# A change to a kernel

A Trainium2 kernel in raw Bass. Each change is traced through the code before it is run; then its result is given, and at the end why.

## The inputs

From the reference program:

~~~python
kernel_name = 'mk_prb_d1_jaxref_r8_bd8a87'
~~~

The reference program's inputs, by name, type and shape:

~~~text
L0_attn_x: float32 [8, 512, 128]
L0_attn_W1q: float32 [128, 128]
L0_attn_b1q: float32 [128]
L0_attn_W2q: float32 [128, 128]
L0_attn_b2q: float32 [128]
L0_attn_W1k: float32 [128, 128]
L0_attn_b1k: float32 [128]
L0_attn_W2k: float32 [128, 128]
L0_attn_b2k: float32 [128]
L0_attn_W1v: float32 [128, 128]
L0_attn_b1v: float32 [128]
L0_attn_W2v: float32 [128, 128]
L0_attn_b2v: float32 [128]
L0_attn_ln_w: float32 [128]
L0_attn_ln_b: float32 [128]
L0_ffn_Ws1: float32 [128, 512]
L0_ffn_bs1: float32 [512]
L0_ffn_Ws2: float32 [256, 128]
L0_ffn_bs2: float32 [128]
L0_ffn_We1: float32 [12, 128, 768]
L0_ffn_be1: float32 [12, 768]
L0_ffn_We2: float32 [12, 384, 128]
L0_ffn_be2: float32 [12, 128]
L0_ffn_Wr: float32 [128, 12]
L0_ffn_br: float32 [12]
~~~

## The kernel

This version passes the check below. Parts that the changes do not touch are left out, as marked.

~~~python
import concourse.bass as bass
from concourse import mybir
from contextlib import ExitStack
P = 128
BATCH, SEQ, D = 8, 512, 128
TOKENS = BATCH * SEQ
TPB = SEQ // P
TILES = TOKENS // P
E, TOP = 12, 2
HS, HR = 2 * D, 3 * D
# ... lines 11 to 23 stand in the diff
ROOTS = 3
INV_SCALE = 1.0 / float(128 * 256) ** 0.5
INV_TAU = 1.0 / 1.5
EIGHT = 8
GROUPS = ((0, 1), (1, 1), (2, 2), (4, 2), (6, 2))
LAST = len(GROUPS) - 1
GT = 2 * TPB
EG = E * GT
# ... lines 32 to 34 left out
WEIGHT_RING = 5
ROW_RING = 8
RESULT_RING = 4
ROWS_AHEAD = 5
UP_BANKS = (4, 5, 6, 7)
# ... lines 40 to 58 left out
C_FIRST = C_WR + E
# ... lines 60 to 65 left out
C_ROUTE = C_BASE + EG
C_MASK = 0
C_TILE = C_MASK + P
C_LAST = C_TILE + EXPERT_TILES * E
# ... lines 70 to 78 left out
W_UP = 2 * HR
W_DOWN = 2 * CR
W_DBIAS = W_DOWN + CR * D
W_ALL = W_DBIAS + D
def block_kernel(nc, x, first_consts, route_consts, last_consts, bias_cols, bias_rows, w1, w2, ws1, ws2, expert1, expert2,
                 pads, out):
    fp32, fp32r, fp16 = mybir.dt.float32, mybir.dt.float32r, mybir.dt.float16
    i32, u32 = mybir.dt.int32, mybir.dt.uint32
    ALU, ACT, AX = mybir.AluOpType, mybir.ActivationFunctionType, mybir.AxisListType
    ds = bass.ds
    x_tiled = x.rearrange("b (t p) d -> p (b t) d", p=P)
    out_tiled = out.rearrange("b (t p) d -> p (b t) d", p=P)
    slot_x = nc.dram_tensor("slot_x", [SLOT_ROWS, WIDE], fp32, kind="Internal").ap()
# ... lines 92 to 96 left out
    with ctx:
        def sb(name, shape, dt=fp32):
            return ctx.enter_context(nc.sbuf_tensor(name, shape, dt))
# ... lines 100 to 103 left out
        x_all = sb("x_all", [P, TILES, D])
        xT_hi, xT_lo = sb("xT_hi", [P, TOKENS], fp32r), sb("xT_lo", [P, TOKENS], fp32r)
        qT_all, kT_all = sb("qT_all", [P, TOKENS]), sb("kT_all", [P, TOKENS])
        v_all = sb("v_all", [P, TILES, D])
        wide = [sb("wide0", [P, TILES, WIDE]), sb("wide1", [P, TILES, WIDE])]
# ... lines 109 to 111 left out
        y_in_sb = [home.rearrange("p (k t d) -> p k t d", k=TOP, d=D) for home in
                   [kT_all[:, n * TOP * SEQ:(n + 1) * TOP * SEQ] for n in range(4)]
                   + [v_all[:, :, :].rearrange("p t d -> p (t d)")[:, n * TOP * SEQ:(n + 1) * TOP * SEQ] for n in range(4)]]
        w1_sb = sb("w1_sb", [P, 3, D])
        parts_hi, parts_lo = sb("parts_hi", [P, 2 * SLOTS], fp32r), sb("parts_lo", [P, 2 * SLOTS], fp32r)
        w1_hi, w1_lo = (parts[:, 0:3 * D].rearrange("p (n d) -> p n d", d=D) for parts in (parts_hi, parts_lo))
        w2_sb = sb("w2_sb", [P, 3, D])
        ws1_sb = sb("ws1_sb", [P, 2 * HS])
        ws1_hi, ws1_lo = sb("ws1_hi", [P, 2 * HS], fp32r), sb("ws1_lo", [P, 2 * HS], fp32r)
        ws2_sb = sb("ws2_sb", [P, CS, D])
        cst1, cst2, cst3 = sb("cst1", [P, C_FIRST]), sb("cst2", [P, C_ROUTE]), sb("cst3", [P, C_LAST])
        bcol, brow = sb("bcol", [P, B_ALL]), sb("brow", [P, R_ALL])
        ident, wr_sb = cst1[:, C_ID:C_ID + P], cst1[:, C_WR:C_WR + E]
        br, expert_no = cst2[:, C_BR:C_BR + E], cst2[:, C_NO:C_NO + EG]
        keep = [cst2[:, C_KEEP1:C_KEEP2], cst2[:, C_KEEP2:C_BASE]]
        base = cst2[:, C_BASE:C_BASE + EG]
        mask, tile_no = cst3[:, C_MASK:C_MASK + P], cst3[:, C_TILE:C_TILE + EXPERT_TILES * E]
        before16, ones16, zeros16 = (sb(n, [P, P], fp16) for n in ("before16", "ones16", "zeros16"))
# ... lines 130 to 145 stand in the diff
        h_sb = sb("h_sb", [P, 2, SEQ])
        gate_sb = sb("gate_sb", [P, CS, SEQ])
        s_all = sb("s_all", [P, 2, 5 * TPB // 2 * P])
        xnT = [s_all[:, b % 4 // 2, (b % 2) * SEQ:(b % 2 + 1) * SEQ] for b in range(BATCH)]
        e1_sb = [sb(f"up{k}", [P, W_UP]) for k in range(WEIGHT_RING)]
        lg, pos = (e1_sb[0][:, n * EG:(n + 1) * EG] for n in range(2))
        picked = e1_sb[0][:, 2 * EG:4 * EG]
# ... lines 153 to 162 stand in the diff
        ys_sb = h_sb[:, :, :].rearrange("p a (u s d) -> p (a u) s d", s=SUB, d=D)
        bank = [ctx.enter_context(nc.psum_tensor(f"bank{i}", [P, 512], fp32)) for i in range(8)]
        first_in, route_in, last_in, cols_in, rows_in, w1_in, w2_in, shared_in = sems(
# ... lines 166 to 169 left out
        set_up, numbered, cast, w1_high, w1_low, ws1_high, ws1_low, q_bias, ln_bias = sems(
            "set_up", "numbered", "cast", "w1_high", "w1_low", "ws1_high", "ws1_low", "q_bias", "ln_bias")
# ... lines 172 to 175 left out
        r_step, r_root, r_cum, r_rank, r_counted, r_pos, r_slot, r_start, r_gap, r_lean, r_weight = sems(
            "r_step", "r_root", "r_cum", "r_rank", "r_counted", "r_pos", "r_slot", "r_start", "r_gap", "r_lean", "r_weight")
        pushed = [sem(f"pushed{g}") for g in range(len(GROUPS))]
        padded = sem("padded")
# ... lines 180 to 183 left out
        e_x = [sem(f"e_x{u}") for u in range(ROW_RING)]
        e_s = [sem(f"e_s{u}") for u in range(ROW_RING)]
        e_w1, e_w2 = ([sem(f"{n}{k}") for k in range(WEIGHT_RING)] for n in ("e_w1", "e_w2"))
        e_tr, e_xhi, e_whi, e_lo = sems("e_tr", "e_xhi", "e_whi", "e_lo")
        e_up, e_gate, e_act, e_y, e_bias, e_yev = sems("e_up", "e_gate", "e_act", "e_y", "e_bias", "e_yev")
# ... lines 189 to 195 left out
        def tiles_of(g):
            b, n = GROUPS[g]
            return slice(b * TPB, (b + n) * TPB)
# ... lines 199 to 211 left out
            return bank[3 - max(0, b - AHEAD) % 2]
        def last_bank(n):
            return (down_bank(BATCH - 1), bank[1])[n]
# ... lines 215 to 221 stand in the diff
        keys_by_token = [s_all[:, u, SEQ:SEQ + (TPB - 1) * P] for u in range(2)]
        state = [s_all[:, u, SEQ + (TPB - 1) * P:SEQ + 2 * (TPB - 1) * P] for u in range(2)]
        block = ctx.enter_context(nc.Block())
        @block.sync
        def _(sp):
            def load_x(g):
                sp.dma_start(x_all[:, tiles_of(g), :], x_tiled[:, tiles_of(g), :]).then_inc(x_in[g], 16)
            sp.dma_start(half(x_all, 0, TPB), half(x_tiled, 0, TPB)).then_inc(x_in[0], 16)
            sp.dma_start(cst1[:, :], first_consts).then_inc(first_in, 16)
            load_x(1)
            sp.dma_start(w1_sb[:, :, :], w1.rearrange("n p d -> p n d")).then_inc(w1_in, 16)
            load_x(2)
            sp.dma_start(cst2[:, :], route_consts).then_inc(route_in, 16)
            sp.dma_start(bcol[:, :], bias_cols).then_inc(cols_in, 16)
            sp.dma_start(w2_sb[:, :, :], w2.rearrange("n p d -> p n d")).then_inc(w2_in, 16)
            load_x(3)
            sp.dma_start(brow[:, :], bias_rows).then_inc(rows_in, 16)
            load_x(4)
            def copy_rows(g):
                sp.wait_ge(a_xn, ready(g))
                sp.wait_ge(a_xn_act, ready(g))
                sp.dma_start(wide[1][:, tiles_of(g), 0:D], xn[:, tiles_of(g), :]).then_inc(a_two[g], 16)
            copy_rows(0)
            copy_rows(1)
            sp.dma_start(ws1_sb[:, :], ws1).then_inc(shared_in, 16)
            sp.dma_start(ws2_sb[:, :, :], ws2.rearrange("(c p) d -> p c d", p=P)).then_inc(shared_in, 16)
# ... lines 248 to 267 stand in the diff
                sp.dma_start(slot_x[rows, :], pads[e * SLOTS:(e + 1) * SLOTS, :]).then_inc(padded, 16)
            sp.wait_ge(r_start, 1)
            for j in range(WEIGHT_RING):
                load_weights(j)
            sp.wait_ge(padded, 16 * (E + 1))
            for g in range(len(GROUPS)):
                sp.wait_ge(pushed[g], 16 * TOP * TPB * GROUPS[g][1])
            for j in range(ROWS_AHEAD):
                load_rows(j)
            for j in range(EXPERT_TILES):
                if j + ROWS_AHEAD < EXPERT_TILES:
# ... lines 279 to 286 stand in the diff
                sp.dma_start(y_in_sb[b], result_tiled[:, :, b * TPB:(b + 1) * TPB, :]).then_inc(y_in[b], 16)
            for b in ADDING_LOADS:
                sp.dma_start(y_in_sb[b][:, 0, :, :], result_tiled[:, 0, b * TPB:(b + 1) * TPB, :]).then_inc(y_in[b], 16)
            for b in STORES:
                sp.wait_ge(x_add, SUMMED[b])
                sp.dma_start(batch(out_tiled, b), batch(x_all, b)).then_inc(stored, 16)
            for n in range(2):
                sp.wait_ge(x_add, HALF_SUMMED[n])
                sp.dma_start(half(batch(out_tiled, BATCH - 1), n), half(batch(x_all, BATCH - 1), n)).then_inc(stored, 16)
            for j in range(EXPERT_TILES - ROW_RING, EXPERT_TILES):
                sp.wait_ge(e_s[j % ROW_RING], rows_landed(j))
            sp.wait_ge(stored, 16 * (BATCH + 1))
        @block.gpsimd
        def _(pool):
            nc.gpsimd.memset(half_neg[:, :], -0.5).then_inc(set_up, 1)
            nc.gpsimd.memset(ones16[:, :], 1.0).then_inc(set_up, 1)
# ... lines 303 to 312 stand in the diff
                nc.gpsimd.tensor_tensor(rstd[:, at], var_eps[:, at], half_neg[:, at], ALU.pow).then_inc(a_rstd, 1)
            def push(g, k):
                pool.wait_ge(r_slot, g + 1)
                pool.wait_ge(a_xn, ready(g))
                pool.wait_ge(a_xn_act, ready(g))
                pool.wait_ge(r_weight, TOP * (g + 1))
                if k:
                    pool.wait_ge(a_two[g], 16)
                for t in range(tiles_of(g).start, tiles_of(g).stop):
# ... lines 322 to 329 stand in the diff
            def c_root_of(n):
                at = slice(SETS[n][0] * TPB, (SETS[n][-1] + 1) * TPB)
                pool.wait_ge(c_var, n + 1)
# ... lines 333 to 336 left out
            pool.wait_ge(numbered, TOP)
# ... lines 338 to 341 left out
            for j in range(EXPERT_TILES):
# ... lines 343 to 345 left out
            for b in ADDING_LOADS:
                pool.wait_ge(y_in[b], 16)
                nc.gpsimd.dma_start(y_in_sb[b][:, 0, :, :], result_tiled[:, 1, b * TPB:(b + 1) * TPB, :],
                                    accum_op=ALU.add).then_inc(y_both[b], 16)
# ... lines 350 to 356 stand in the diff
                for t in range(b * TPB + 2, (b + 1) * TPB):
                    last = nc.scalar.activation(xn[:, t, :], x_all[:, t, :], ACT.Identity, bias=shift[:, t:t + 1],
                                                scale=rstd[:, t:t + 1])
                last.then_inc(a_xn_act, 1)
            def a_out(b):
# ... lines 362 to 365 left out
                nc.scalar.activation(xnT[b], bank[4 + b % 2][:, :], ACT.Copy).then_inc(a_st, 1)
                nc.scalar.activation(xT_hi[:, b * SEQ:(b + 1) * SEQ], bank[4 + b % 2][:, :], ACT.Copy).then_inc(a_hi, 1)
            def gelu(m):
# ... lines 369 to 372 left out
                nc.scalar.activation(h_sb[:, m % 2, :], bank[m % 2][:, :], ACT.Gelu, bias=bcol[:, B_1 + n:B_1 + n + 1]).then_inc(b_gelu, 1)
# ... lines 374 to 387 left out
            nc.scalar.activation(w1_hi[:, :, :], w1_sb[:, :, :], ACT.Copy).then_inc(w1_high, 1)
# ... lines 389 to 396 left out
            for m in range(ITEMS):
# ... lines 398 to 415 left out
                if m == ITEMS - 7:
                    act.wait_ge(shared_in, 32)
                    nc.scalar.activation(ws1_hi[:, :], ws1_sb[:, :], ACT.Copy).then_inc(ws1_high, 1)
            def shared_gate(b, c):
# ... lines 420 to 423 left out
                nc.scalar.activation(gate_sb[:, c, :], shared_banks(b, c)[0][:, :], ACT.Gelu,
                                     bias=bcol[:, B_S1 + CS + c:B_S1 + CS + c + 1]).then_inc(d_gate, 1)
            def keys_out(b, at):
# ... lines 427 to 429 left out
                nc.scalar.activation(keys_by_token[b % 2], bank[at][:, 0:(TPB - 1) * P], ACT.Copy).then_inc(c_key, 1)
            def attention_out(b, at):
                act.wait_ge(c_o, b + 1)
                nc.scalar.activation(batch(o_all, b), bank[at][:, :].rearrange("p (t d) -> p t d", d=D), ACT.Copy).then_inc(c_out, 1)
# ... lines 434 to 443 left out
            def weight_high(j):
                k = j % WEIGHT_RING
                act.wait_ge(e_w1[k], 16 * (j // WEIGHT_RING) + 16)
                if j >= 2:
                    act.wait_ge(e_up, CR * (j - 1))
                nc.scalar.activation(e1_hi[j % 2], e1_sb[k][:, :], ACT.Copy).then_inc(e_whi, 1)
# ... lines 450 to 467 stand in the diff
                if b + 2 < BATCH:
                    keys_out(b + 2, PAIRS[(b + 2) % 3][1])
                if b == BATCH - 3:
                    act.wait_ge(d_a, CS * (AHEAD - 1))
                    weight_high(0)
                elif b == BATCH - 2:
                    shared_gate(AHEAD - 1, 0)
                elif b == BATCH - 1:
                    shared_gate(AHEAD - 1, 1)
                attention_out(b, PAIRS[b % 3][1])
# ... lines 478 to 490 stand in the diff
                if 0 <= j - NORMAL_FROM < TILES:
                    attention_normal(j - NORMAL_FROM)
                expert_gate(j, 2)
            weigh_rows(EXPERT_TILES - 2)
            weigh_rows(EXPERT_TILES - 1)
            act.wait_ge(e_act, CR * EXPERT_TILES)
# ... lines 497 to 501 left out
        def _(dve):
            steps = [0]
            def begun(ins):
                steps[0] += 1
                ins.then_inc(r_step, 1)
            def settle():
                dve.wait_ge(r_step, steps[0])
            def step(ins):
                begun(ins)
                settle()
            def moment_sums(at, counter):
                even, odd = stats[:, at, 1], stats[:, at, 4]
                nc.vector.tensor_tensor(mean[:, at], even, odd, ALU.add).then_inc(counter, 1)
                nc.vector.tensor_tensor(diff[:, at], even, odd, ALU.subtract).then_inc(counter, 1)
                nc.vector.tensor_tensor(var_eps[:, at], stats[:, at, 2], stats[:, at, 5], ALU.add).then_inc(counter, 1)
            def moment_parts(at, counter, n):
                dve.wait_ge(counter, 6 * n + 3)
                nc.vector.tensor_tensor(diff[:, at], diff[:, at], diff[:, at], ALU.mult).then_inc(counter, 1)
                nc.vector.tensor_scalar(var_eps[:, at], var_eps[:, at], 1.0 / D, EPS, ALU.mult, ALU.add).then_inc(counter, 1)
                nc.vector.tensor_scalar(mean[:, at], mean[:, at], 0.5, None, ALU.mult).then_inc(counter, 1)
            def variance(at, counter, n, made):
                dve.wait_ge(counter, 6 * n + 6)
                nc.vector.scalar_tensor_tensor(var_eps[:, at], diff[:, at], 0.25, var_eps[:, at], ALU.mult, ALU.add).then_inc(made, 1)
# ... lines 525 to 539 left out
            def a_shifts(g):
# ... lines 541 to 545 left out
                nc.vector.scalar_tensor_tensor(shift[:, at], mean[:, at], -1.0, rstd[:, at], ALU.mult, ALU.mult).then_inc(a_shift, 1)
# ... lines 547 to 577 left out
            def a_low(b):
                dve.wait_ge(a_hi, b + 1)
                at = slice(b * SEQ, (b + 1) * SEQ)
                nc.vector.tensor_tensor(xT_lo[:, at], xnT[b], xT_hi[:, at].bitcast(fp32), ALU.subtract).then_inc(a_lo, 1)
            def weights(g):
                at = tiles_of(g)
                dve.wait_ge(numbered, TOP)
                dve.wait_ge(r_lean, g + 1)
                for k in range(TOP):
                    nc.vector.tensor_scalar(wide[k][:, at, D + 1], lean[:, at], 0.5 if k else -0.5, 0.5, ALU.mult, ALU.add).then_inc(r_weight, 1)
            def values(b):
                m = 3 * b + 2
                dve.wait_ge(b_o, m + 1)
                nc.vector.tensor_tensor(batch(v_all, b), bank[2 + m % 2][:, :].rearrange("p (t d) -> p t d", d=D),
                                        over_tiles(brow[:, R_B2V:R_B2V + D]), ALU.add).then_inc(b_v, 1)
# ... lines 593 to 632 left out
            def counted(g):
                q = Group(g)
                settle()
                nc.vector.tensor_tensor_scan(cum[g][:, :, :].rearrange("p e t -> p (e t)"), keep[GROUPS[g][1] - 1],
                                             marks[g][:, :, :].rearrange("p e t -> p (e t)"), 0.0, ALU.mult, ALU.add).then_inc(r_cum, 1)
                nc.vector.tensor_tensor(gap[:, q.at], q.best[:, :, 1], q.best[:, :, 0], ALU.subtract).then_inc(r_gap, 1)
# ... lines 639 to 674 left out
            def place(g):
                q = Group(g)
                dve.wait_ge(r_rank, g + 1)
                nc.vector.tensor_tensor(q.et(q.pos), q.et(q.bank[:, 0:E * q.n]), q.base, ALU.add).then_inc(r_pos, 1)
                dve.wait_ge(r_pos, g + 1)
                step(nc.vector.tensor_tensor(q.picked.rearrange("p (k n) -> p k n", k=TOP), q.choice,
                                             q.pos.unsqueeze(1).to_broadcast([P, TOP, E * q.n]), ALU.mult))
                step(nc.vector.tensor_reduce(slot_f[:, :, q.at], q.picked.rearrange("p (k e t) -> p k t e", k=TOP, t=q.n), AX.X, ALU.add))
                nc.vector.tensor_copy(slot[:, :, q.at], slot_f[:, :, q.at]).then_inc(r_slot, 1)
            def je(ap):
                return ap.rearrange("p (j e) -> p j e", e=E)
            def over_j(ap):
                return ap.unsqueeze(1).to_broadcast([P, EXPERT_TILES, E])
            def count_tiles():
                counts = bank[6 + LAST % 2][:, EG:EG + E]
# ... lines 690 to 720 stand in the diff
                dve.wait_ge(d_a, n + 1)
                dve.wait_ge(d_gate, n + 1)
                if b >= 2 and c == 0:
                    dve.wait_ge(d_y, b - 1)
                nc.vector.scalar_tensor_tensor(shared_act[:, b % 2, c, :], shared_banks(b, c)[1][:, :], bcol[:, B_S1 + c:B_S1 + c + 1],
                                               gate_sb[:, c, :], ALU.add, ALU.mult).then_inc(d_act, 1)
# ... lines 727 to 732 left out
            def add_bias(b):
                dve.wait_ge(ln_bias, 1)
                dve.wait_ge(x_add, last_add[b])
                added(b, nc.vector.tensor_tensor(batch(x_all, b), batch(x_all, b), over_tiles(lnb_bs2), ALU.add))
            def add_shared(b):
                dve.wait_ge(d_y, b + 1)
                dve.wait_ge(x_add, last_add[b])
                added(b, nc.vector.tensor_tensor(batch(x_all, b), batch(x_all, b),
                                                 down_bank(b)[:, :].rearrange("p (t d) -> p t d", d=D), ALU.add))
            def scores_diag(b, at):
# ... lines 743 to 745 left out
                nc.vector.tensor_tensor(own_scores[b % 2].rearrange("p (t s) -> p t s", s=P),
                                        bank[at][:, :].rearrange("p (t s) -> p t s", s=P), over_tiles(mask), ALU.mult).then_inc(c_mask, 1)
            def states_out(b, at):
# ... lines 749 to 751 left out
                to = state[b % 2]
                nc.vector.tensor_copy(to[:, 0:P], bank[at][:, 0:P]).then_inc(c_sum, 1)
                dve.wait_ge(c_sum, 2 * b + 1)
                nc.vector.tensor_tensor(to[:, P:2 * P], bank[at][:, P:2 * P], to[:, 0:P], ALU.add).then_inc(c_sum, 1)
                dve.wait_ge(c_sum, 2 * b + 2)
                nc.vector.tensor_tensor(to[:, 2 * P:3 * P], bank[at][:, 2 * P:3 * P], to[:, P:2 * P], ALU.add).then_inc(c_state, 1)
# ... lines 758 to 762 left out
            def attention_moments(n):
                dve.wait_ge(c_stat, SETS[n][-1] + 1)
                moments(slice(SETS[n][0] * TPB, (SETS[n][-1] + 1) * TPB), c_step, n, c_var)
            def attention_shift(n):
                at = slice(SETS[n][0] * TPB, (SETS[n][-1] + 1) * TPB)
                dve.wait_ge(c_root, n + 1)
                nc.vector.scalar_tensor_tensor(shift[:, at], mean[:, at], -1.0, rstd[:, at], ALU.mult, ALU.mult).then_inc(c_shift, 1)
            def scale_attention(b):
                dve.wait_ge(c_on, TPB * (b + 1))
                nc.vector.tensor_tensor(batch(o_all, b), batch(o_all, b), over_tiles(brow[:, R_LNW:R_LNW + D]), ALU.mult).then_inc(c_w, 1)
            def add_attention(b):
# ... lines 774 to 780 stand in the diff
            a_shifts(0)
            a_normal(0)
            a_moments(1)
            dve.wait_ge(w1_high, 1)
            nc.vector.tensor_tensor(w1_lo[:, :, :], w1_sb[:, :, :], w1_hi[:, :, :].bitcast(fp32), ALU.subtract).then_inc(w1_low, 1)
# ... lines 786 to 790 left out
            nc.vector.tensor_copy(before16[:, :], cst2[:, C_BEFORE:C_BEFORE + P]).then_inc(cast, 1)
# ... lines 792 to 833 left out
            nc.vector.tensor_tensor(lnb_bs2, lnb_bs2, brow[:, R_BS2:R_BS2 + D], ALU.add).then_inc(ln_bias, 1)
# ... lines 835 to 842 left out
            nc.vector.tensor_tensor(ws1_lo[:, :], ws1_sb[:, :], ws1_hi[:, :].bitcast(fp32), ALU.subtract).then_inc(ws1_low, 1)
# ... lines 844 to 849 left out
            for b in range(AHEAD - 1):
                shared_product(b, 0)
                shared_product(b, 1)
                if b:
# ... lines 854 to 862 stand in the diff
                dve.wait_ge(e_whi, j + 1)
                nc.vector.tensor_tensor(e1_lo[j % 2], e1_sb[j % WEIGHT_RING][:, :], e1_hi[j % 2].bitcast(fp32),
                                        ALU.subtract).then_inc(e_lo, 1)
            def rows_low(j):
                dve.wait_ge(e_xhi, j + 1)
# ... lines 868 to 897 stand in the diff
                else:
                    shared_product(AHEAD - 1, 1)
            attention_stats(BATCH - 2)
# ... lines 901 to 912 stand in the diff
                    expert_rows(j - 1)
                expert_act(j, 2)
                if j == 0:
# ... lines 916 to 928 left out
            expert_rows(EXPERT_TILES - 1)
            def add_choice(b, k):
                dve.wait_ge(y_in[b], 16)
                dve.wait_ge(x_add, last_add[b])
                added(b, nc.vector.tensor_tensor(batch(x_all, b), batch(x_all, b), y_in_sb[b][:, k, :, :], ALU.add))
            def add_last(n):
                dve.wait_ge(d_y, BATCH + n)
                dve.wait_ge(x_add, last_add[BATCH - 1])
                to = half(batch(x_all, BATCH - 1), n)
                added(BATCH - 1, nc.vector.tensor_tensor(to, to, half(last_bank(n)[:, :].rearrange("p (t d) -> p t d", d=D), n), ALU.add))
            def add_both(b):
                dve.wait_ge(y_both[b], 16)
                dve.wait_ge(x_add, last_add[b])
                added(b, nc.vector.tensor_tensor(batch(x_all, b), batch(x_all, b), y_in_sb[b][:, 0, :, :], ALU.add))
# ... lines 943 to 966 left out
        def _(pe):
            mm = nc.tensor.matmul
            def split_mm(dst, w_high, w_low, x_high, x_low):
                mm(dst, w_high, x_high, start=True, stop=False)
                mm(dst, w_high, x_low, start=False, stop=False)
                return mm(dst, w_low, x_high, start=False, stop=True)
# ... lines 973 to 979 stand in the diff
                pe.wait_ge(a_xn, b + 1)
                pe.wait_ge(a_xn_act, b + 1)
                if b >= 2:
# ... lines 983 to 986 left out
            def logits(b):
# ... lines 988 to 991 left out
                for t in range(TPB):
                    n = (b - GROUPS[g][0]) * TPB + t
                    last = mm(bank[6 + g % 2][:, n * E:(n + 1) * E], xnT[b][:, t * P:(t + 1) * P], wr_sb, start=True, stop=True)
                last.then_inc(a_lg, 1)
            def ranks(g):
                n = GROUPS[g][1] * TPB
                pe.wait_ge(r_cum, g + 1)
                to = bank[6 + g % 2]
                mm(to[:, 0:E * n], before16[:, :], marks[g][:, :, 1:n + 1], start=True, stop=False)
                last = mm(to[:, 0:E * n], ones16[:, :], cum[g][:, :, 0:n], start=False, stop=True)
                if g == LAST:
                    last = mm(to[:, EG:EG + E], ones16[:, :], cum[g][:, :, n], start=True, stop=True)
                last.then_inc(r_rank, 1)
            def hidden_high(m):
                b, n = m // 3, m % 3
                to, at = bank[m % 2][:, :], slice(b * SEQ, (b + 1) * SEQ)
# ... lines 1008 to 1011 left out
                mm(to, w1_hi[:, n, :], xT_hi[:, at], start=True, stop=False)
                mm(to, w1_lo[:, n, :], xT_hi[:, at], start=False, stop=False)
            def hidden_low(m):
                b, n = m // 3, m % 3
                to, at = bank[m % 2][:, :], slice(b * SEQ, (b + 1) * SEQ)
                if n == 0:
                    pe.wait_ge(a_lo, b + 1)
                mm(to, w1_hi[:, n, :], xT_lo[:, at], start=False, stop=True).then_inc(b_h, 1)
# ... lines 1020 to 1022 left out
            def second(m):
# ... lines 1024 to 1030 left out
                if n < 2:
                    mm(bank[2 + u][:, :], w2_sb[:, n, :], h_sb[:, u, :], start=True, stop=True).then_inc(b_o, 1)
# ... lines 1033 to 1036 left out
            def shared_up(b, c):
                n = CS * b + c
                gate, to = shared_banks(b, c)
# ... lines 1040 to 1043 left out
                split_mm(gate[:, :], ws1_hi[:, cols], ws1_lo[:, cols], xT_hi[:, at], xT_lo[:, at]).then_inc(d_g, 1)
# ... lines 1045 to 1051 left out
                split_mm(to[:, :], ws1_hi[:, cols], ws1_lo[:, cols], xT_hi[:, at], xT_lo[:, at]).then_inc(d_a, 1)
# ... lines 1053 to 1089 left out
            def shared_down(b):
# ... lines 1091 to 1101 left out
                for t in range(TPB):
                    to = last_bank(2 * t // TPB) if b == BATCH - 1 else down_bank(b)
# ... lines 1104 to 1121 left out
            def states(b, at):
                pe.wait_ge(c_key, b + 1)
                pe.wait_ge(c_mask, b + 1)
                for i in range(TPB - 1):
                    last = mm(bank[at][:, i * P:(i + 1) * P], keys_by_token[b % 2][:, i * P:(i + 1) * P], v_all[:, b * TPB + i, :],
                              start=True, stop=True)
                last.then_inc(c_s, 1)
            def attend(b, at):
                pe.wait_ge(c_state, b + 1)
                for i in range(TPB):
                    to = bank[at][:, i * D:(i + 1) * D]
                    last = mm(to, own_scores[b % 2][:, i * P:(i + 1) * P], v_all[:, b * TPB + i, :], start=True, stop=(i == 0))
                    if i:
                        last = mm(to, tile(qT_all, b, i), state[b % 2][:, (i - 1) * P:i * P], start=False, stop=True)
# ... lines 1136 to 1142 left out
            pe.wait_ge(r_counted, 2)
            diag(0, 6)
            keys(0, 7)
            shared_down(AHEAD - 2)
            diag(1, 0)
# ... lines 1148 to 1167 stand in the diff
                if c == 0 and j == 0:
                    pe.wait_ge(d_gate, CS * AHEAD + 1)
                elif c == 0 and j == 1:
# ... lines 1171 to 1180 stand in the diff
                states(b, PAIRS[b % 3][0])
                if b + 2 < BATCH:
                    diag(b + 2, PAIRS[(b + 2) % 3][0])
                    keys(b + 2, PAIRS[(b + 2) % 3][1])
                elif b == BATCH - 2:
# ... lines 1186 to 1192 left out
            for j in range(EXPERT_TILES - 1):
                for c in range(CR):
# ... lines 1195 to 1199 left out
            j = EXPERT_TILES - 1
            expert_up(j, 0)
            for c in range(CR):
# ... lines 1203 to 1205 left out
            for c in range(CR):
# ... lines 1207 to 1213 left out
def kernel(**inputs):
# ... lines 1215 to 1228 left out
    pads = np.zeros((PADS, WIDE), np.float32)
# ... lines 1230 to 1232 left out
    rows = np.concatenate([a("attn_b2v"), a("attn_ln_w"), a("attn_ln_b"), a("ffn_bs2")])
# ... lines 1234 to 1249 left out
~~~

## The check

Each version is built for the chip and then run in the instruction-level simulator with its race detector on. The run must end, and the outputs must be finite and agree with the reference within bounds. A version can fail by a data race, a semaphore race, a deadlock, NaN or inf, wrong values, a read of memory that it has not written, or a refusal by the build. The simulator fills memory that was never written with NaN and refuses most reads of bytes that still belong to an earlier tile.

## Change 1, to the kernel above

~~~diff
--- before.py
+++ after.py
@@ -11,13 +11,13 @@
 CS, CR = HS // P, HR // P
 SLOTS = 256
 SUB = SLOTS // P
-EXPERT_TILES = (TOP * TOKENS + E * (SLOTS - 1)) // SLOTS
-LEAST_TILES = TOP * TOKENS // SLOTS
-EMPTY_TILES = EXPERT_TILES - LEAST_TILES
+WHOLE_TILES = TOP * TOKENS // SLOTS
+HALF_TILES = (TOP * TOKENS + E * (P - 1)) // P - SUB * WHOLE_TILES
+EXPERT_TILES = WHOLE_TILES + HALF_TILES
 REGION = TOKENS + SLOTS
 SLOT_ROWS = (E + 1) * REGION
 WIDE = D + 4
-PADS = (E + EMPTY_TILES) * SLOTS
+PADS = E * SLOTS + HALF_TILES * P
 RESULT_ROWS = TOP * TOKENS + PADS
 EPS = 1e-5
 GUESS = float(0x5F3759DF)
@@ -130,16 +130,16 @@
         qbias = sb("qbias", [P, 1])
         lnb_bs2 = brow[:, R_LNB:R_LNB + D]
         half_neg, table_in = sb("half_neg", [P, TILES]), sb("table_in", [P, 1])
-        ones_e = sb("ones_e", [P, E])
+        ones_e = sb("ones_e", [P, E + 2])
         stats = sb("stats", [P, TILES, 6])
         mean, rstd, shift, var_eps, diff = (sb(n, [P, TILES]) for n in ("mean", "rstd", "shift", "var_eps", "diff"))
         shared_act = sb("shared_act", [P, 2, CS, SEQ])
         choice = sb("choice", [P, TOP, EG], fp16)
         marks, cum = ([sb(f"{n}{g}", [P, E, k * TPB + 1], fp16) for g, (b, k) in enumerate(GROUPS)] for n in ("marks", "cum"))
         slot_f, slot = sb("slot_f", [P, TOP, TILES]), sb("slot", [P, TOP, TILES], u32)
-        tiles_f, tile_end = sb("tiles_f", [P, E]), sb("tile_end", [P, E])
-        cnt_i, tiles_i, pad_at = (sb(n, [P, E], i32) for n in ("cnt_i", "tiles_i", "pad_at"))
+        cnt_i, units_i, pairs_i, pad_at = (sb(n, [P, E], i32) for n in ("cnt_i", "units_i", "pairs_i", "pad_at"))
         owner_f, began_f = sb("owner_f", [P, EXPERT_TILES]), sb("began_f", [P, EXPERT_TILES])
+        rest_from = sb("rest_from", [P, 1])
         owner_at, start_at = sb("owner_at", [P, EXPERT_TILES], i32), sb("start_at", [P, EXPERT_TILES], i32)
         homes_i, landed = sb("homes_i", [P, ROW_RING], i32), sb("landed", [P, ROW_RING], i32)
         gap, lean = sb("gap", [P, TILES]), sb("lean", [P, TILES])
@@ -153,10 +153,16 @@
         best, best_at = (e1_sb[0][:, 4 * EG + n * GT * EIGHT:4 * EG + (n + 1) * GT * EIGHT].rearrange("p (t n) -> p t n", n=EIGHT)
                          for n in range(2))
         best_at = best_at.bitcast(u32)
-        ended, since = (e1_sb[n][:, 0:EXPERT_TILES * E] for n in (1, 2))
+        ended, since, rest_ended, rest_since = (e1_sb[n][:, 0:EXPERT_TILES * E] for n in (1, 2, 3, 4))
+        spare = e1_sb[1][:, EXPERT_TILES * E:W_UP]
+        rest_owner, rest_began, in_rest = (spare[:, n * EXPERT_TILES:(n + 1) * EXPERT_TILES] for n in range(3))
+        spare = e1_sb[2][:, EXPERT_TILES * E:W_UP]
+        units_f, unit_end, rest_end, rest_step = (spare[:, n * E:(n + 1) * E] for n in range(4))
+        pairs_f, pair_end, taken = (spare[:, (4 + n) * E + 2 * n:(5 + n) * E + 2 * n + 2 - n // 2] for n in range(3))
         e2_sb = [sb(f"down{k}", [P, W_ALL]) for k in range(WEIGHT_RING)]
         e1_hi, e1_lo = ([xT[:, u * W_UP:(u + 1) * W_UP] for u in range(2)] for xT in (xT_hi, xT_lo))
         xsT_hi, xsT_lo = ([parts[:, u * SLOTS:(u + 1) * SLOTS] for u in range(2)] for parts in (parts_hi, parts_lo))
+        xsT_whole = [cst2[:, u * P:(u + 1) * P] for u in range(2)]
         xs_sb = [room[1][:, u * SUB * WIDE:(u + 1) * SUB * WIDE].rearrange("p (s w) -> p s w", s=SUB) for u in range(ROW_RING)]
         eact = room[0][:, 0:2 * CR * SLOTS].rearrange("p (u c s) -> p u c s", u=2, c=CR)
         egate = gate_sb[:, :, :].rearrange("p a (b s) -> p (a b) s", s=SLOTS)
@@ -215,7 +221,11 @@
         def over_tiles(ap):
             return ap.unsqueeze(1).to_broadcast([P, TPB, D])
         def rows_landed(j):
-            return 16 * SUB * (j // ROW_RING + 1)
+            return 16 * sum(halves(i) for i in range(j % ROW_RING, j + 1, ROW_RING))
+        def halves(j):
+            return SUB if j < WHOLE_TILES else 1
+        def rows_out(j):
+            return sum(halves(i) for i in range(j + 1))
         def evacuated(m):
             return 2 * (m // 3) + m % 3 + 1
         own_scores = [s_all[:, u, 0:SEQ] for u in range(2)]
@@ -248,20 +258,20 @@
             copy_rows(2)
             sp.dma_start(cst3[:, :], last_consts).then_inc(last_in, 16)
             copy_rows(3)
-            sp.dma_start(slot_x[E * REGION:E * REGION + EMPTY_TILES * SLOTS, :], pads[E * SLOTS:PADS, :]).then_inc(padded, 16)
+            sp.dma_start(slot_x[E * REGION:E * REGION + HALF_TILES * P, :], pads[E * SLOTS:PADS, :]).then_inc(padded, 16)
             copy_rows(4)
             def load_weights(j):
                 k = j % WEIGHT_RING
                 rows = ds(sp.value_load(owner_at[0:1, j:j + 1], min_val=0, max_val=(E - 1) * P), P)
                 if j >= WEIGHT_RING:
-                    sp.wait_ge(e_yev, SUB * (j - WEIGHT_RING + 1))
+                    sp.wait_ge(e_yev, rows_out(j - WEIGHT_RING))
                 sp.dma_start(e1_sb[k][:, :], expert1_rows[rows, :]).then_inc(e_w1[k], 16)
                 sp.dma_start(e2_sb[k][:, :], expert2_rows[rows, :]).then_inc(e_w2[k], 16)
             def load_rows(j):
-                rows = ds(sp.value_load(start_at[0:1, j:j + 1], min_val=0, max_val=SLOT_ROWS - SLOTS), SLOTS)
+                rows = ds(sp.value_load(start_at[0:1, j:j + 1], min_val=0, max_val=SLOT_ROWS - halves(j) * P), halves(j) * P)
                 if j >= ROW_RING:
                     sp.wait_ge(e_s[j % ROW_RING], rows_landed(j - ROW_RING))
-                sp.dma_start(xs_sb[j % ROW_RING], slot_x[rows, :].rearrange("(p s) w -> p s w", s=SUB)).then_inc(e_x[j % ROW_RING], 16)
+                sp.dma_start(xs_sb[j % ROW_RING][:, 0:halves(j), :], slot_x[rows, :].rearrange("(p s) w -> p s w", s=halves(j))).then_inc(e_x[j % ROW_RING], 16)
             sp.wait_ge(r_counted, 1)
             for e in range(E):
                 rows = ds(sp.value_load(pad_at[0:1, e:e + 1], min_val=0, max_val=E * REGION - SLOTS), SLOTS)
@@ -279,8 +289,9 @@
                     load_rows(j + ROWS_AHEAD)
                 if j + WEIGHT_RING < EXPERT_TILES:
                     load_weights(j + WEIGHT_RING)
-            counts = [sp.value_load(landed[0:1, at:at + 1], min_val=16 * SUB * (LEAST_TILES // ROW_RING),
-                                    max_val=16 * SUB * ((EXPERT_TILES + ROW_RING - 1) // ROW_RING)) for at in range(ROW_RING)]
+            counts = [sp.value_load(landed[0:1, at:at + 1], min_val=16 * SUB * (WHOLE_TILES // ROW_RING),
+                                    max_val=16 * (SUB * (WHOLE_TILES // ROW_RING) + (HALF_TILES + ROW_RING - 1) // ROW_RING))
+                      for at in range(ROW_RING)]
             for u in range(ROW_RING):
                 sp.wait_ge(e_s[u], counts[ROW_RING - 1 - u])
             for b in LOADS:
@@ -303,10 +314,11 @@
             nc.gpsimd.memset(zeros16[:, :], 0.0).then_inc(set_up, 1)
             nc.gpsimd.memset(ones_e[:, :], 1.0).then_inc(set_up, 1)
             nc.gpsimd.memset(marks[0][:, :, :], 0.0).then_inc(set_up, 1)
+            nc.gpsimd.memset(pairs_f[:, :], 0.0).then_inc(set_up, 1)
             for k in range(TOP):
                 nc.gpsimd.iota(wide[k][:, :, D:WIDE].bitcast(u32), [[1, TILES], [0, WIDE - D]], base=k * TOKENS,
                                channel_multiplier=TILES).then_inc(numbered, 1)
-            pool.wait_ge(set_up, 5)
+            pool.wait_ge(set_up, 6)
             def a_root(g):
                 at = tiles_of(g)
                 pool.wait_ge(a_var, g + 1)
@@ -322,8 +334,8 @@
                     nc.gpsimd.indirect_dma_start(slot_x, bass.IndirectOffsetOnAxis(ap=slot[:, k, t:t + 1], axis=0),
                                                  wide[k][:, t, :], None).then_inc(pushed[g], 16)
             def scatter_rows(j):
-                for s in range(SUB):
-                    pool.wait_ge(e_yev, SUB * j + s + 1)
+                for s in range(halves(j)):
+                    pool.wait_ge(e_yev, rows_out(j) - halves(j) + s + 1)
                     nc.gpsimd.indirect_dma_start(
                         result, bass.IndirectOffsetOnAxis(ap=xs_sb[j % ROW_RING][:, s, D:D + 1].bitcast(u32), axis=0),
                         ys_sb[:, j % RESULT_RING, s, :], None).then_inc(e_s[j % ROW_RING], 16)
@@ -350,7 +362,7 @@
         @block.scalar
         def _(act):
             nc.scalar.dma_start(half(x_all, 1, TPB), half(x_tiled, 1, TPB)).then_inc(x_half, 16)
-            act.wait_ge(set_up, 5)
+            act.wait_ge(set_up, 6)
             nc.scalar.activation(table_in[:, :], half_neg[:, 0:1], ACT.Gelu)
             def a_normal(b):
                 act.wait_ge(a_shift, [b < f + n for f, n in GROUPS].index(True) + 1)
@@ -450,18 +462,21 @@
             def rows_high(j):
                 act.wait_ge(e_tr, j + 1)
                 nc.scalar.activation(xsT_hi[j % 2], bank[2][:, 0:SLOTS], ACT.Copy).then_inc(e_xhi, 1)
+            def rows_whole(j):
+                act.wait_ge(e_tr, j + 1)
+                nc.scalar.activation(xsT_whole[j % 2], bank[2][:, 0:P], ACT.Copy).then_inc(e_xhi, 1)
             def expert_gate(j, c):
-                m = CR * j + c
+                m, n = CR * j + c, halves(j) * P
                 if c == 0:
                     act.wait_ge(e_w2[j % WEIGHT_RING], 16 * (j // WEIGHT_RING) + 16)
                 act.wait_ge(e_up, m + 1)
                 if m == 0:
                     act.wait_ge(d_act, CS * AHEAD + 1)
-                nc.scalar.activation(egate[:, m % 4, :], bank[UP_BANKS[m % 4]][:, 0:SLOTS], ACT.Gelu,
+                nc.scalar.activation(egate[:, m % 4, 0:n], bank[UP_BANKS[m % 4]][:, 0:n], ACT.Gelu,
                                      bias=e2_sb[j % WEIGHT_RING][:, CR + c:CR + c + 1]).then_inc(e_gate, 1)
             def weigh_rows(j):
                 act.wait_ge(e_bias, j + 1)
-                for n in range(SUB):
+                for n in range(halves(j)):
                     nc.scalar.activation(ys_sb[:, j % RESULT_RING, n, :], ys_sb[:, j % RESULT_RING, n, :], ACT.Copy,
                                          scale=xs_sb[j % ROW_RING][:, n, D + 1:D + 2]).then_inc(e_yev, 1)
             for b in range(BATCH):
@@ -478,13 +493,16 @@
             rows_high(0)
             shared_gate(AHEAD, 0)
             for j in range(EXPERT_TILES):
-                if j + 1 < EXPERT_TILES:
+                if j + 1 < WHOLE_TILES:
                     weight_high(j + 1)
                 if j + 1 == EXPERT_TILES:
                     weigh_rows(j - 2)
                 expert_gate(j, 0)
                 if j + 1 < EXPERT_TILES:
-                    rows_high(j + 1)
+                    if j + 1 < WHOLE_TILES:
+                        rows_high(j + 1)
+                    else:
+                        rows_whole(j + 1)
                     if j >= 2:
                         weigh_rows(j - 2)
                 expert_gate(j, 1)
@@ -690,31 +708,54 @@
                 dve.wait_ge(r_rank, LAST + 1)
                 dve.wait_ge(last_in, 16)
                 nc.vector.tensor_tensor(pad_at[:, :], counts, base.rearrange("p (e t) -> p e t", t=GT)[:, :, 0], ALU.add).then_inc(r_counted, 1)
-                nc.vector.tensor_scalar(cnt_i[:, :], counts, float(SLOTS - 1), None, ALU.add).then_inc(r_counted, 1)
+                nc.vector.tensor_scalar(cnt_i[:, :], counts, float(P - 1), None, ALU.add).then_inc(r_counted, 1)
                 dve.wait_ge(r_counted, 2)
-                step(nc.vector.tensor_scalar(tiles_i[:, :], cnt_i[:, :], SLOTS.bit_length() - 1, None, ALU.arith_shift_right))
-                step(nc.vector.tensor_copy(tiles_f[:, :], tiles_i[:, :]))
-                step(nc.vector.tensor_tensor_scan(tile_end[:, :], ones_e[:, :], tiles_f[:, :], 0.0, ALU.mult, ALU.add))
+                begun(nc.vector.tensor_scalar(units_i[:, :], cnt_i[:, :], P.bit_length() - 1, None, ALU.arith_shift_right))
+                step(nc.vector.tensor_scalar(pairs_i[:, :], cnt_i[:, :], SLOTS.bit_length() - 1, None, ALU.arith_shift_right))
+                begun(nc.vector.tensor_copy(units_f[:, :], units_i[:, :]))
+                step(nc.vector.tensor_copy(pairs_f[:, 1:E + 1], pairs_i[:, :]))
+                begun(nc.vector.tensor_tensor_scan(unit_end[:, :], ones_e[:, 0:E], units_f[:, :], 0.0, ALU.mult, ALU.add))
+                step(nc.vector.tensor_tensor_scan(pair_end[:, :], ones_e[:, :], pairs_f[:, :], 0.0, ALU.mult, ALU.add))
+            def share_tiles():
+                settle()
+                step(nc.vector.tensor_scalar(pair_end[:, :], pair_end[:, :], float(WHOLE_TILES), None, ALU.min))
+                begun(nc.vector.tensor_tensor(taken[:, :], pair_end[:, 1:E + 2], pair_end[:, 0:E + 1], ALU.subtract))
+                step(nc.vector.scalar_tensor_tensor(rest_end[:, :], pair_end[:, 1:E + 1], -2.0, unit_end[:, :], ALU.mult, ALU.add))
+                begun(nc.vector.tensor_scalar(rest_end[:, :], rest_end[:, :], pair_end[:, E:E + 1], None, ALU.add))
+                begun(nc.vector.scalar_tensor_tensor(rest_step[:, :], taken[:, 1:E + 1], 2.0, units_f[:, :], ALU.mult, ALU.subtract))
+                begun(nc.vector.scalar_tensor_tensor(rest_from[:, :], taken[:, 0:1], 2.0, pair_end[:, E:E + 1], ALU.mult, ALU.add))
             def ended_regions():
                 settle()
-                begun(nc.vector.tensor_tensor(je(ended), over_j(tile_end[:, :]), je(tile_no), ALU.is_le))
+                begun(nc.vector.tensor_tensor(je(ended), over_j(pair_end[:, 1:E + 1]), je(tile_no), ALU.is_le))
+                begun(nc.vector.tensor_tensor(je(rest_ended), over_j(rest_end[:, :]), je(tile_no), ALU.is_le))
             def owners():
                 settle()
                 begun(nc.vector.tensor_reduce(owner_f[:, :], je(ended), AX.X, ALU.add))
+                begun(nc.vector.tensor_reduce(rest_owner[:, :], je(rest_ended), AX.X, ALU.add))
             def ended_tiles():
                 settle()
-                begun(nc.vector.tensor_tensor(je(since), je(ended), over_j(tiles_f[:, :]), ALU.mult))
+                begun(nc.vector.tensor_tensor(je(since), je(ended), over_j(taken[:, 0:E]), ALU.mult))
+                begun(nc.vector.tensor_tensor(je(rest_since), je(rest_ended), over_j(rest_step[:, :]), ALU.mult))
             def begins():
                 settle()
                 begun(nc.vector.tensor_reduce(began_f[:, :], je(since), AX.X, ALU.add))
+                begun(nc.vector.tensor_reduce(rest_began[:, :], je(rest_since), AX.X, ALU.add))
             def starts():
                 settle()
-                nc.vector.tensor_tensor(began_f[:, :], je(tile_no)[:, :, 0], began_f[:, :], ALU.subtract)
-                step(nc.vector.tensor_scalar(homes_i[:, :], je(tile_no)[:, 0:ROW_RING, 0], tile_end[:, E - 1:E], None, ALU.add))
-                nc.vector.scalar_tensor_tensor(began_f[:, :], owner_f[:, :], float(REGION // SLOTS), began_f[:, :], ALU.mult, ALU.add)
-                step(nc.vector.tensor_scalar(homes_i[:, :], homes_i[:, :], ROW_RING.bit_length() - 1, None, ALU.arith_shift_right))
-                nc.vector.tensor_scalar(start_at[:, :], began_f[:, :], float(SLOTS), None, ALU.mult)
-                nc.vector.tensor_scalar(landed[:, :], homes_i[:, :], float(16 * SUB), None, ALU.mult)
+                no = je(tile_no)[:, :, 0]
+                begun(nc.vector.tensor_scalar(in_rest[:, :], no, pair_end[:, E:E + 1], None, ALU.is_ge))
+                begun(nc.vector.tensor_tensor(began_f[:, :], no, began_f[:, :], ALU.subtract))
+                begun(nc.vector.tensor_tensor(owner_f[:, :], owner_f[:, :], rest_owner[:, :], ALU.add))
+                step(nc.vector.tensor_scalar(homes_i[:, :], no[:, 0:ROW_RING], rest_end[:, E - 1:E], None, ALU.add))
+                begun(nc.vector.scalar_tensor_tensor(began_f[:, :], began_f[:, :], 2.0, rest_began[:, :], ALU.mult, ALU.add))
+                begun(nc.vector.scalar_tensor_tensor(owner_f[:, :], in_rest[:, :], float(-E), owner_f[:, :], ALU.mult, ALU.add))
+                begun(nc.vector.tensor_scalar(homes_i[:, :], homes_i[:, :], ROW_RING.bit_length() - 1, None, ALU.arith_shift_right))
+                step(nc.vector.scalar_tensor_tensor(rest_owner[:, :], no, rest_from[:, :], in_rest[:, :], ALU.subtract, ALU.mult))
+                begun(nc.vector.scalar_tensor_tensor(began_f[:, :], owner_f[:, :], float(REGION // P), began_f[:, :], ALU.mult, ALU.add))
+                nc.vector.tensor_scalar(landed[:, :], homes_i[:, :], 16.0, 16.0 * (SUB - 1) * (WHOLE_TILES // ROW_RING), ALU.mult, ALU.add)
+                settle()
+                step(nc.vector.tensor_tensor(began_f[:, :], began_f[:, :], rest_owner[:, :], ALU.subtract))
+                nc.vector.tensor_scalar(start_at[:, :], began_f[:, :], float(P), None, ALU.mult)
                 nc.vector.tensor_scalar(owner_at[:, :], owner_f[:, :], float(E - 1), float(P), ALU.min, ALU.mult).then_inc(r_start, 1)
             def shared_product(b, c):
                 n = CS * b + c
@@ -774,7 +815,7 @@
                 dve.wait_ge(c_w, b + 1)
                 dve.wait_ge(x_add, last_add[b])
                 added(b, nc.vector.tensor_tensor(batch(x_all, b), batch(x_all, b), batch(o_all, b), ALU.add))
-            dve.wait_ge(set_up, 5)
+            dve.wait_ge(set_up, 6)
             a_stats(0)
             a_moments(0)
             a_stats(1)
@@ -854,9 +895,14 @@
                     add_shared(b - 1)
                 if b == 0:
                     count_tiles()
+                    share_tiles()
+                elif b == 1:
                     ended_regions()
+                    owners()
+                else:
+                    ended_tiles()
             scores_diag(0, 6)
-            owners()
+            begins()
             add_shared(AHEAD - 2)
             scores_diag(1, 0)
             def weight_low(j):
@@ -868,30 +914,27 @@
                 nc.vector.tensor_tensor(xsT_lo[j % 2], bank[2][:, 0:SLOTS], xsT_hi[j % 2].bitcast(fp32),
                                         ALU.subtract).then_inc(e_lo, 1)
             def expert_act(j, c):
-                m = CR * j + c
+                m, n = CR * j + c, halves(j) * P
                 dve.wait_ge(e_gate, m + 1)
-                nc.vector.scalar_tensor_tensor(eact[:, j % 2, c, :], bank[UP_BANKS[m % 4]][:, SLOTS:2 * SLOTS],
+                nc.vector.scalar_tensor_tensor(eact[:, j % 2, c, 0:n], bank[UP_BANKS[m % 4]][:, SLOTS:SLOTS + n],
                                                e2_sb[j % WEIGHT_RING][:, c:c + 1],
-                                               egate[:, m % 4, :], ALU.add, ALU.mult).then_inc(e_act, 1)
+                                               egate[:, m % 4, 0:n], ALU.add, ALU.mult).then_inc(e_act, 1)
             def expert_rows(j):
                 dve.wait_ge(e_y, j + 1)
                 if j >= RESULT_RING:
                     dve.wait_ge(e_s[(j - RESULT_RING) % ROW_RING], rows_landed(j - RESULT_RING))
-                nc.vector.tensor_tensor(ys_sb[:, j % RESULT_RING, :, :], bank[j % 2][:, 0:SUB * D].rearrange("p (s d) -> p s d", d=D),
-                                        e2_sb[j % WEIGHT_RING][:, W_DBIAS:W_ALL].unsqueeze(1).to_broadcast([P, SUB, D]),
+                n = halves(j)
+                nc.vector.tensor_tensor(ys_sb[:, j % RESULT_RING, 0:n, :], bank[j % 2][:, 0:n * D].rearrange("p (s d) -> p s d", d=D),
+                                        e2_sb[j % WEIGHT_RING][:, W_DBIAS:W_ALL].unsqueeze(1).to_broadcast([P, n, D]),
                                         ALU.add).then_inc(e_bias, 1)
             for b in range(BATCH):
                 states_out(b, PAIRS[b % 3][0])
-                if b == 0:
-                    ended_tiles()
-                elif b == 1:
-                    starts()
                 if 0 < b < BATCH - 1:
                     attention_stats(b - 1)
                 if b + 2 < BATCH:
                     scores_diag(b + 2, PAIRS[(b + 2) % 3][0])
                     if b == 0:
-                        begins()
+                        starts()
                 elif b == BATCH - 2:
                     weight_low(0)
                     shared_product(AHEAD - 1, 0)
@@ -901,12 +944,12 @@
             rows_low(0)
             shared_product(AHEAD, 0)
             for j in range(EXPERT_TILES):
-                if j + 1 < EXPERT_TILES:
+                if j + 1 < WHOLE_TILES:
                     weight_low(j + 1)
                 expert_act(j, 0)
-                if j + 1 < EXPERT_TILES:
+                if j + 1 < WHOLE_TILES:
                     rows_low(j + 1)
-                else:
+                elif j + 1 == EXPERT_TILES:
                     expert_rows(j - 1)
                 expert_act(j, 1)
                 if 0 < j < EXPERT_TILES - 1:
@@ -973,7 +1016,7 @@
             def warm():
                 for _ in range(8):
                     mm(bank[7][:, 0:P], zeros16[:, :], zeros16[:, :], start=True, stop=True)
-            pe.wait_ge(set_up, 5)
+            pe.wait_ge(set_up, 6)
             with pe.Fori(0, WARM // 8) as i:
                 warm()
             def transposes(b):
@@ -1148,20 +1191,26 @@
             keys(1, 1)
             def slot_transposes(j):
                 pe.wait_ge(e_x[j % ROW_RING], 16 * (j // ROW_RING) + 16)
-                for s in range(SUB):
+                for s in range(halves(j)):
                     last = nc.tensor.transpose(bank[2][:, s * P:(s + 1) * P], xs_sb[j % ROW_RING][:, s, 0:D], ident)
                 last.then_inc(e_tr, 1)
             def expert_up(j, c):
-                m, u = CR * j + c, j % 2
-                if c == 0:
+                m, u, k = CR * j + c, j % 2, j % WEIGHT_RING
+                if c == 0 and j < WHOLE_TILES:
                     pe.wait_ge(e_lo, 2 * j + 2)
+                elif c == 0:
+                    pe.wait_ge(e_w1[k], 16 * (j // WEIGHT_RING) + 16)
+                    pe.wait_ge(e_xhi, j + 1)
                 if m >= 4:
                     pe.wait_ge(e_act, m - 3)
                 to = bank[UP_BANKS[m % 4]]
-                at = slice((2 * c + 1) * P, (2 * c + 2) * P)
-                split_mm(to[:, 0:SLOTS], e1_hi[u][:, at], e1_lo[u][:, at], xsT_hi[u], xsT_lo[u])
-                at = slice(2 * c * P, (2 * c + 1) * P)
-                split_mm(to[:, SLOTS:2 * SLOTS], e1_hi[u][:, at], e1_lo[u][:, at], xsT_hi[u], xsT_lo[u]).then_inc(e_up, 1)
+                gate, act = slice((2 * c + 1) * P, (2 * c + 2) * P), slice(2 * c * P, (2 * c + 1) * P)
+                if j < WHOLE_TILES:
+                    split_mm(to[:, 0:SLOTS], e1_hi[u][:, gate], e1_lo[u][:, gate], xsT_hi[u], xsT_lo[u])
+                    split_mm(to[:, SLOTS:2 * SLOTS], e1_hi[u][:, act], e1_lo[u][:, act], xsT_hi[u], xsT_lo[u]).then_inc(e_up, 1)
+                else:
+                    mm(to[:, 0:P], e1_sb[k][:, gate], xsT_whole[u], start=True, stop=True)
+                    mm(to[:, SLOTS:SLOTS + P], e1_sb[k][:, act], xsT_whole[u], start=True, stop=True).then_inc(e_up, 1)
             def expert_down(j, c):
                 u = j % 2
                 pe.wait_ge(e_act, CR * j + c + 1)
@@ -1171,10 +1220,10 @@
                     pe.wait_ge(d_act, CS * AHEAD + 1)
                 if c == 0 and j >= 2:
                     pe.wait_ge(e_bias, j - 1)
-                for s in range(SUB):
+                for s in range(halves(j)):
                     last = mm(bank[u][:, s * D:(s + 1) * D], eact[:, u, c, s * P:(s + 1) * P],
                               e2_sb[j % WEIGHT_RING][:, W_DOWN + c * D:W_DOWN + (c + 1) * D],
-                              start=(c == 0 and s == 0), stop=(c == CR - 1 and s == SUB - 1))
+                              start=(c == 0 and s == 0), stop=(c == CR - 1 and s == halves(j) - 1))
                 if c == CR - 1:
                     last.then_inc(e_y, 1)
             for b in range(BATCH):
~~~

### Trace

1. Hunks in order.
- Constants: `WHOLE_TILES`, `HALF_TILES`, a new `EXPERT_TILES`, a new `PADS`.
- Buffers: `ones_e` gains two columns. `units_i`, `pairs_i` and `rest_from` are new. `tiles_f`, `tile_end` and `tiles_i` go.
- Scratch views inside `e1_sb[1..4]`, and `xsT_whole` inside `cst2`.
- `rows_landed`, `halves` and `rows_out` feed the counts on `e_s` and `e_yev`.
- SP: the pad copy, `load_weights`, `load_rows` and the `landed` bounds. Pool: a sixth `set_up` memset, and `scatter_rows`.
- ACT: `rows_whole`, narrower gate and weighing. DVE: tile arithmetic, a moved schedule, narrower `expert_act` and `expert_rows`. PE: `slot_transposes`, `expert_up` and `expert_down`.

2. Constants. TOP*TOKENS = 8192, so `WHOLE_TILES` = 32. (8192 + 12*127)//128 = 75, so `HALF_TILES` = 75 - 64 = 11 and `EXPERT_TILES` = 43. The old value was 11252//256 = 43, so `C_LAST`, which uses it, keeps its size.

3. Scratch views. 43*12 = 516 of `W_UP` = 768 columns leaves 252. In `e1_sb[1]`, three views of 43 take 129. In `e1_sb[2]` the four views of 12 end at 48. `pairs_f` is 48:62, `pair_end` 62:76, `taken` 76:89. The widths are 14, 14 and 13, with no overlap. Each generator is consumed by its unpacking before `spare` is rebound.
Does a weight load overwrite them early? SP does `sp.wait_ge(r_start, 1)` before `load_weights(0)`, and `r_start` sits on the last DVE instruction of `starts`. Closed.

4. `set_up`. The memsets are half_neg, ones16, zeros16, ones_e, marks[0] and now pairs_f, which makes 6. The pool, ACT, DVE and PE waits become 6. DVE writes `pairs_f[:, 1:E + 1]` only after its wait, so columns 0 and 13 keep zero and the scan reads 14 written columns of `pairs_f` and of `ones_e`.

5. Do the tiles cover all rows? Let U be the sum of ceil(cnt/128). Per expert, pairs are units >> 1. `pair_end` is capped at 32; its column 12 is the total T.
If the cap binds, the tiles used are 32 + (U - 64), at most 43. If not, they are (U + odd)/2, at most (75+12)/2 = 43 after flooring. The minimum is 32 either way, so a tile below 32 is never empty.
When T is, say, 28, tiles 28 to 31 are single leftover units run at 256 rows. Such a unit is its expert's last, starts below cnt and ends no later than cnt + 255. The pad copy writes `SLOTS` rows from cnt, so every row is written and no other tile takes them.

6. Start formula. For a whole tile, `rest_end` is at least T, so `rest_ended` is 0 and `in_rest` is 0; the start is 2*(no - taken before it) + 34*owner, in units of 128 (REGION/P = 34).
For a rest tile all 12 pair ends have passed: 2(no - T) + rest_began - (no - 2*taken[0] - T) = no - T + 2*taken[0] + rest_began. `rest_step[e]` = 2*taken[e+1] - units[e], so that sum gives 2*taken[owner] plus the place among its leftovers. Owner is 12 + rest_owner - 12. All correct.
An empty tile gives owner 12 and start 12*34 + no - rest_end[11]. The largest offset is 42 - 32 = 10, inside the 11*128 rows copied to `slot_x[E * REGION:...]`. The later `min` clamps owner_at to 11.

7. DVE hazards. The Trainium skill says the drain does not make a same-engine read-after-write safe, so each pair is checked.
- `units_i`/`pairs_i`, their copies, and the two scans each end in a `step`, which waits for all begun work.
- `share_tiles` settles, caps in place with a step, then `taken` and `rest_end` end in a step before the three readers.
- `ended_regions`, `owners`, `ended_tiles`, `begins` and `starts` each open with `settle()`.
- In `starts`, `in_rest`, `began_f`, `owner_f` and `homes_i` settle before the second group. `rest_owner` is overwritten only after its read settled. `landed` reads `homes_i` after the step on `rest_owner`. `began_f` settles again before the subtract, and `start_at` follows a step.
No pair is open.

8. Does `ended_tiles` run? It is in the `else` of `for b in range(AHEAD - 1)`, so it needs AHEAD of at least 4. That constant is left out. A larger AHEAD merely repeats the same product, because neither input is modified until `starts`. The remaining question cannot be settled from the printed lines.

9. `landed`. For ring place u the nonempty tiles number n = (tiles + 7 - u) >> 3, at least 4. The first four are whole: 4*32 = 128, then 16 each, so 16n + 64. The code multiplies by 16 and adds 16*1*4 = 64. At n = 6 this is 160, and the maximum given is 16*(8+2) = 160. Minimum 128 matches.
`rows_landed(34)` for place 2 is 32*4 + 16 = 144. `load_rows(j)` waits for tile j-8 to land before that place is reused, so increments of successive tiles on one `e_s` stay apart.

10. `e_yev`. `weigh_rows` adds `halves(j)`. Tile 31 ends at 64, tile 32 at 65, tile 42 at 75. `scatter_rows(32)` waits 65 - 1 + 0 + 1 = 65. `load_weights(37)` waits `rows_out(32)` = 65. That chain passes through e_bias, e_y, e_act and e_up, so PE's direct reads of `e1_sb[k]` for tile 32 have ended.

11. Dropped `e_lo` for half tiles. `weight_low` and `rows_low` run for 0 to 31, giving 64; `expert_up(31,0)` waits 64. For j = 32, PE waits `e_w1[2]` at 16*6+16 = 112 and `e_xhi` at 33. ACT has made 32 `rows_high` plus one `rows_whole`, so 33 arrives. DVE has no `rows_low` left, so `e_xhi` alone covers the last reader of bank[2]. The exact PE place of `slot_transposes(j+1)` is left out and unchanged.

12. `xsT_whole` in `cst2`. Are the constants still needed? The last printed read is `base` in `count_tiles`. It is ordered through r_start, e_x, e_tr to ACT's first write at tile 32. `cst2` holds E, EG, keeps, base and a 128-column `C_BEFORE` block; 12 + 96 + 96 + 128 alone exceeds 256 columns.
Reuse: `rows_whole(j+1)` follows `expert_gate(j, 0)`, whose e_up wait means PE has finished every `expert_up` of tile j-1, the earlier user of that half. Closed.

13. PE and narrow shapes. The half-tile `mm` has both operands fp32 in SBUF and 128 output columns in one bank. The second `start=True` in that bank comes after the first group is complete, and the skill's PSUM page says only bits are cleared, not data. Gate and act read `0:128` and `256:384`, exactly what was written. `expert_down` closes at `halves(j) - 1`, and `expert_rows` reads `0:n * D`. Only s = 0 of `ys_sb` is weighed and scattered.

14. DVE loop end. For j from 31 to 41 the first slot does nothing and `expert_rows(j-1)` comes after act 1; at j = 42 the `elif` runs `expert_rows(41)`, then the tail does 42. Each tile is served once.

15. Weighing. No fault is found. The riskiest new access is PE's read of `xsT_whole` in the former constants; `pe.wait_ge(e_xhi, j + 1)` and the e_up wait in `expert_gate` close it. The remaining risk is the unseen AHEAD. The forecast is a pass.

Verdict before the run: it passes the check (chance of passing: 87 in 100).

### Result

The version passed the check.

## Why change 1 passed

A near version failed with a data race:

~~~text
RaceCondition: Single-core race (core 0)
WRITE(up1) without proper synchronization with prior op READ(up1) which is DVE instruction #300, but this WRITE is only synchronized with DVE instructions through #299.
Prior Instruction I-3844 : DVE TensorScalarPtr wait:S[r_step]>=63 out=[dt.float32@began_f_set:[[43, 128], [1, 43]]] in=[dt.float32@began_f_set:[[43, 128], [1, 43]], 2, dt.float32@up1_set+559:[[768, 128], [1, 43]]] op0=AluOpType.mult reverse0=False op1=AluOpType.add reverse1=False apply_transpose=False is_tensor_scalar_addr=False is_scalar_tensor_tensor=True is_tensor_tensor_scan=False negate_second_output=False  update:S[r_step]++1
[cut]
~~~

From that version to this one:

~~~diff
--- before.py
+++ after.py
@@ -751,9 +751,9 @@
                 begun(nc.vector.scalar_tensor_tensor(owner_f[:, :], in_rest[:, :], float(-E), owner_f[:, :], ALU.mult, ALU.add))
                 begun(nc.vector.tensor_scalar(homes_i[:, :], homes_i[:, :], ROW_RING.bit_length() - 1, None, ALU.arith_shift_right))
-                step(nc.vector.scalar_tensor_tensor(rest_began[:, :], no, rest_from[:, :], in_rest[:, :], ALU.subtract, ALU.mult))
+                step(nc.vector.scalar_tensor_tensor(rest_owner[:, :], no, rest_from[:, :], in_rest[:, :], ALU.subtract, ALU.mult))
                 begun(nc.vector.scalar_tensor_tensor(began_f[:, :], owner_f[:, :], float(REGION // P), began_f[:, :], ALU.mult, ALU.add))
                 nc.vector.tensor_scalar(landed[:, :], homes_i[:, :], 16.0, 16.0 * (SUB - 1) * (WHOLE_TILES // ROW_RING), ALU.mult, ALU.add)
                 settle()
-                step(nc.vector.tensor_tensor(began_f[:, :], began_f[:, :], rest_began[:, :], ALU.subtract))
+                step(nc.vector.tensor_tensor(began_f[:, :], began_f[:, :], rest_owner[:, :], ALU.subtract))
                 nc.vector.tensor_scalar(start_at[:, :], began_f[:, :], float(P), None, ALU.mult)
                 nc.vector.tensor_scalar(owner_at[:, :], owner_f[:, :], float(E - 1), float(P), ALU.min, ALU.mult).then_inc(r_start, 1)
~~~

The near version broke on scratch reuse in `starts`. One group issues `began_f` = 2*`began_f` + `rest_began`, which reads `rest_began`, and three instructions later needs a place for the rest offset.

The passing code puts that offset in `rest_owner`. Its only read in `starts` before that, the add into `owner_f`, comes before the `step` on `homes_i`. That step waits for every begun increment of `r_step`, so the read is finished before the overwrite. The offset is then read after the later `settle()`.

The near version wrote the offset into `rest_began`. The message names the reader: a mult/add with immediate 2, reading `up1_set+559`, and 559 = 516 + 43 is `rest_began`. It is DVE instruction #300, and the write to `up1` is synchronized only through #299. The writing instruction is cut from the message, but the two versions differ only in the buffer that holds the offset, and the one with `rest_owner` passes, so the writer is the differing line `step(nc.vector.scalar_tensor_tensor(rest_began[:, :], no, rest_from[:, :], in_rest[:, :], ...`. Between reader and writer stand only `begun` instructions, with no wait.

The deciding rule comes from the message and the diff: between vector instructions like these two, a write must be synchronized with an earlier read of the same bytes, even on one engine. The code supplies the wait through `step` and `settle`. The vector engine page of the Trainium skill speaks of read-after-write, not of this write-after-read; its effect on a chip is not run.

The trace in hindsight. The forecast was right. Step 7 decided it: "`rest_owner` is overwritten only after its read settled" is exactly what separates this version from the near one, though the step did not contrast it with the unsettled read of `rest_began`. Recounted: 43 tiles, 252 spare columns, 160 as the largest `landed`, 65 for `e_yev` and 112 for `e_w1[2]` all hold. Step 8 rested on the left-out value of AHEAD, step 11 on the left-out place of `slot_transposes`, and step 12 on left-out reads of `cst2`. The pass settles these for the simulator only.

To carry over. When a change reuses scratch within a group of vector instructions that are begun without waits, check that every earlier read of the chosen buffer lies before the last settling wait, not only that its value is no longer needed.
